# A change to a kernel

A Trainium2 kernel in Tile. Each change is traced through the code before it is run; then its result is given, and at the end why.

## The inputs

From the reference program:

~~~python
kernel_name = 'mk_adaln_ffn_d2_seqx_r8_e472f6'
~~~

The reference program's inputs, by name, type and shape:

~~~text
x: float32 [32, 128, 128]
cond_1024: float32 [32, 128]
L0_cond_gate_w: float32 [384, 4]
L0_cond_gate_b: float32 [4]
L0_cond_time_w: float32 [128, 8]
L0_cond_time_b: float32 [8]
L0_cond_ew1: float32 [4, 128, 512]
L0_cond_eb1: float32 [4, 512]
L0_cond_ew2: float32 [4, 512, 128]
L0_cond_eb2: float32 [4, 128]
L0_cond_sw1: float32 [128, 512]
L0_cond_sb1: float32 [512]
L0_cond_sw2: float32 [512, 128]
L0_cond_sb2: float32 [128]
L0_ffn_w_router: float32 [128, 8]
L0_ffn_w_gating: float32 [128, 8]
L0_ffn_w_gate: float32 [8, 128, 512]
L0_ffn_w_up: float32 [8, 128, 512]
L0_ffn_w_down: float32 [8, 512, 128]
L1_cond_W_router: float32 [8, 256]
L1_cond_router_bias: float32 [8]
L1_cond_s_w1: float32 [2, 256, 128]
L1_cond_s_w3: float32 [2, 256, 128]
L1_cond_s_w2: float32 [2, 128, 256]
L1_cond_r_w1: float32 [8, 128, 128]
L1_cond_r_w2: float32 [8, 128, 128]
L1_ffn_U1: float32 [128, 32]
L1_ffn_V1: float32 [32, 512]
L1_ffn_b1: float32 [512]
L1_ffn_U2: float32 [512, 32]
L1_ffn_V2: float32 [32, 128]
L1_ffn_b2: float32 [128]
~~~

## The kernel

This version passes the check below. Parts that the changes do not touch are left out, as marked.

~~~python
from contextlib import ExitStack
import numpy as np
import concourse.bass as bass
import concourse.tile as tile
from concourse import mybir
from concourse._compat import with_exitstack
F32 = mybir.dt.float32
I32 = mybir.dt.int32
BF16 = mybir.dt.bfloat16
AF = mybir.ActivationFunctionType
ALU = mybir.AluOpType
AX = mybir.AxisListType
P = 128
B, S, D = 32, 128, 128
BB = 4
TB = BB * S
NB = B // BB
SB = 4
NS = NB // SB
NT = B * S // P
H = 512
NC = H // P
E0, EF, E1 = 4, 8, 8
NHEAD = S // 3
NPROP = S - 2 * NHEAD
ORDER = np.r_[0:NHEAD, 2 * NHEAD : S, NHEAD : 2 * NHEAD]
NO_WRIST = (0, NHEAD + NPROP)
NO_HEAD = (NHEAD, S)
SEEN = ((0, S), NO_WRIST, NO_HEAD, (0, S))
NSEEN = float(NHEAD + NPROP)
NSLOT = 2 * B + E0
NPAIR = NSLOT // 2
PAIR = (("w1", H), ("w2", NC * D), ("mask", S), ("eb1", NC), ("eb2", 1))
COLS = (
    ("sb1", NC), ("sb2", 1), ("b1", NC), ("b2", 1),
    ("gate_w", 3 * E0), ("cond", B), ("time_w", 2 * E0), ("wr", 32), ("r1x", 32), ("r1t", E1),
    ("u1", 32), ("u2", NC * 32),
    ("slot", NSLOT), ("odd", B // 2), ("earlier", B), ("batch", 1),
)
COLS32 = (("v1", H), ("v2", D))
ROWS = (("gate_b", E0), ("time_b", 2 * E0), ("rbias", E1))
def columns(cols):
    out, at = {}, 0
    for name, n in cols:
        out[name] = slice(at, at + n)
        at += n
    return out, at
AT, NCOLS = columns(COLS)
AT32, NCOLS32 = columns(COLS32)
ATROW, NROW = columns(ROWS)
ATP, NPCOLS = columns(PAIR)
# ... lines 52 to 55 left out
):
    nc = tc.nc
    V = nc.vector
    cpool = ctx.enter_context(tc.tile_pool(name="const", bufs=1))
    wpool = ctx.enter_context(tc.tile_pool(name="weights", bufs=1))
    apool = ctx.enter_context(tc.tile_pool(name="acts", bufs=1))
    work = ctx.enter_context(tc.tile_pool(name="work", bufs=2))
    dram = ctx.enter_context(tc.tile_pool(name="dram", bufs=1, space=bass.MemoryType.DRAM))
    psum = ctx.enter_context(tc.tile_pool(name="psum", bufs=1, space=bass.MemoryType.PSUM))
    def mm_tile(name):
        return psum.tile([P, TB], F32, tag="mm", name=name, bufs=6)
    def y_tile(name):
        return psum.tile([P, TB], F32, tag="y", name=name, bufs=2)
    def const(shape, name, dtype=F32):
        return cpool.tile(shape, dtype, tag=name, name=name)
    par = const([P, NCOLS], "par")
    par32 = const([P, NCOLS32], "par32")
    rows = const([P, NROW], "rows")
    sw1_t = wpool.tile([P, H], F32, tag="sw1", name="sw1_t")
    sw2_t = wpool.tile([P, NC, D], F32, tag="sw2", name="sw2_t")
    wg_t = wpool.tile([P, EF, H], F32, tag="wg", name="wg_t")
    wu_t = wpool.tile([P, EF, H], F32, tag="wu", name="wu_t")
    wd_t = wpool.tile([P, EF, NC, D], F32, tag="wd", name="wd_t")
    xall = apool.tile([P, NB * TB], F32, tag="x", name="xall")
    c0all = apool.tile([P, NB * TB], F32, tag="c", name="c0all")
    xT = [xall[:, b * TB : (b + 1) * TB] for b in range(NB)]
    c0T = [c0all[:, b * TB : (b + 1) * TB] for b in range(NB)]
    ident = const([P, P], "ident")
    nc.scalar.dma_start(out=sw1_t, in_=sw1)
    nc.sync.dma_start(out=xT[0], in_=x[0])
    nc.scalar.dma_start(out=par, in_=packed)
    nc.sync.dma_start(out=xT[1], in_=x[1])
    nc.sync.dma_start(out=sw2_t, in_=sw2.rearrange("(c p) d -> p c d", p=P))
    for blk in range(2, NB):
        nc.sync.dma_start(out=xT[blk], in_=x[blk])
    nc.sync.dma_start(out=rows, in_=row.partition_broadcast(P))
    nc.sync.dma_start(out=ident, in_=eye)
# ... lines 93 to 98 left out
    downs_t = [work.tile([P, TB], F32, tag="fin", name=f"downs{i}", bufs=4) for i in range(3)]
    for to, w in zip(downs_t, (s_w2, r_w2[: E1 // 2], r_w2[E1 // 2 :])):
        n = w.shape[0]
        nc.sync.dma_start(out=to.rearrange("p (e f) -> p e f", e=n), in_=w.rearrange("e d f -> d e f"))
    def col(name, i=0, n=1):
        return par[:, AT[name].start + i : AT[name].start + i + n]
    ones = const([B, P], "ones")
    nc.gpsimd.memset(ones, 1.0)
    zero = const([P, D // 2], "zero", BF16)
    nc.gpsimd.memset(zero, 0.0)
    tri = const([P, E1, E1], "tri")
    nc.gpsimd.memset(tri, 0.0)
    for e in range(1, E1):
        nc.gpsimd.memset(tri[:, e, :e], 1.0)
    def batches(t):
        return t.rearrange("p (b t) -> p b t", b=BB)
    def top2(scores, n, T, E, tag):
        shape = [n, T, E, E]
        gt = work.tile(shape, F32, tag=f"gt{tag}", name=f"gt{tag}", bufs=1)
        eq = work.tile(shape, F32, tag=f"eq{tag}", name=f"eq{tag}", bufs=1)
        others = scores.unsqueeze(2).to_broadcast(shape)
        own = scores.unsqueeze(3).to_broadcast(shape)
        before = tri[:n, :E, :E].unsqueeze(1).to_broadcast(shape)
        V.tensor_tensor(gt, others, own, ALU.is_gt)
        V.tensor_tensor(eq, others, own, ALU.is_equal)
        V.tensor_tensor(eq, eq, before, ALU.mult)
        V.tensor_tensor(gt, gt, eq, ALU.add)
        rank = work.tile([n, T, E], F32, tag=f"rank{tag}", name=f"rank{tag}")
        V.tensor_reduce(rank, gt, AX.X, ALU.add)
        mask = work.tile([n, T, E], F32, tag=f"mask{tag}", name=f"mask{tag}")
        V.tensor_scalar(mask, rank, 1.5, None, ALU.is_lt)
        return mask
    def pipelined(units, up, down, after=None):
        held = up(*units[0])
        for i, unit in enumerate(units):
            nxt = up(*units[i + 1]) if i + 1 < len(units) else None
            down(*unit, held)
            if after is not None:
                after(*unit)
            held = nxt
# ... lines 139 to 141 left out
    full, hp, wp, head, prop, wrist = (const([P, B], n) for n in ("full", "hp", "wp", "hd", "pr", "wr"))
    def sums(blk):
        xb = batches(xT[blk])
        at = slice(blk * BB, (blk + 1) * BB)
        lo = 0
        for to, n in ((head, NHEAD), (prop, NPROP), (wrist, NHEAD)):
            V.tensor_reduce(to[:, at], xb[:, :, lo : lo + n], AX.X, ALU.add)
            lo += n
    between = {}
    def before(*point):
        for do in between.pop(point, ()):
            do()
    def by_columns(ps, w, x, n):
        for at in range(0, P, n):
            own = slice(at, at + n)
            nc.tensor.matmul(ps[own, :], lhsT=w[:, own], rhs=x, start=True, stop=True)
    fold = const([P, 4 + E1, 32], "fold")
    def fold_down():
        ps = mm_tile("fold_ps")
        downs = [t[:, i * P : (i + 1) * P] for t in downs_t for i in range(4)]
        for k, w in enumerate(downs):
            nc.tensor.matmul(ps[:, 32 * k : 32 * (k + 1)], lhsT=w, rhs=par[:, AT["u1"]], start=True, stop=True)
        flat = fold.rearrange("p k r -> p (k r)")
        V.tensor_scalar(flat[:, : 4 * 32], ps[:, : 4 * 32], 0.125, None, ALU.mult)
        V.tensor_scalar(flat[:, 4 * 32 :], ps[:, 4 * 32 : 12 * 32], 0.25, None, ALU.mult)
    def hidden(ps, h, rhs, w, bias, unit):
        for c in range(NC):
            before("up", *unit, c)
            nc.tensor.matmul(ps[c], lhsT=w[:, c * P : (c + 1) * P], rhs=rhs, start=True, stop=True)
            nc.scalar.activation(h[:, c, :], ps[c], AF.Gelu_apprx_tanh, bias=bias[:, c : c + 1])
    def project(w, h, n, name, unit=()):
        y = y_tile(name)
        for c in range(NC):
            before("down", *unit, c)
            nc.tensor.matmul(y[:, :n], lhsT=w[:, c, :], rhs=h[:, c, :n], start=(c == 0), stop=(c == NC - 1))
        return y
    FIRST = NB - 3
    def shared_up(blk):
        h = work.tile([P, NC, TB], F32, tag="h", name=f"hs0_{blk}", bufs=3)
        ps = [mm_tile(f"us_{blk}_{c}") for c in range(NC)]
        hidden(ps, h, xT[blk], sw1_t, col("sb1", 0, NC), ("s", blk))
        if blk < 2:
            for b in range(4 * blk, 4 * blk + 4):
                sums(b)
        return h
    def shared_down(blk, h):
        y = project(sw2_t, h, TB, f"ys_{blk}", ("s", blk))
        if blk >= FIRST:
            V.scalar_tensor_tensor(c0T[blk], y, col("sb2"), c0T[blk], ALU.add, ALU.add)
        else:
            V.tensor_scalar(c0T[blk], y, col("sb2"), None, ALU.add)
    gl = const([B, 1, E0], "gl")
    gl2 = gl.rearrange("p o e -> p (o e)")
    tsb = const([B, E1], "tsb")
    def cond_gates():
        V.tensor_tensor(hp, head, prop, ALU.add)
        V.tensor_tensor(wp, wrist, prop, ALU.add)
        V.tensor_tensor(full, hp, wrist, ALU.add)
        V.tensor_scalar(full, full, 1.0 / S, None, ALU.mult)
        V.tensor_scalar(hp, hp, 1.0 / NSEEN, None, ALU.mult)
        V.tensor_scalar(wp, wp, 1.0 / NSEEN, None, ALU.mult)
        gps = mm_tile("gate_ps")
        for i, agg in enumerate((full, hp, wp)):
            nc.tensor.matmul(
                gps[:B, :E0], lhsT=agg, rhs=col("gate_w", i * E0, E0), start=(i == 0), stop=(i == 2)
            )
        mps = mm_tile("mod_ps")
        nc.tensor.matmul(mps[:B, : 2 * E0], lhsT=sT, rhs=col("time_w", 0, 2 * E0), start=True, stop=True)
        tps = mm_tile("t_ps")
        nc.tensor.matmul(tps[:B, :E1], lhsT=cT, rhs=col("r1t", 0, E1), start=True, stop=True)
        V.tensor_copy(tsb, tps[:B, :E1])
        mod = const([B, 2 * E0], "mod")
        stat = const([B, 4], "stat")
        V.tensor_tensor(gl2, gps[:B, :E0], rows[:B, ATROW["gate_b"]], ALU.add)
        V.tensor_tensor(mod, mps[:B, : 2 * E0], rows[:B, ATROW["time_b"]], ALU.add)
        V.tensor_scalar(mod[:, :E0], mod[:, :E0], 1.0, None, ALU.add)
        V.tensor_tensor(gl2, gl2, mod[:, :E0], ALU.mult)
        V.tensor_tensor(gl2, gl2, mod[:, E0:], ALU.add)
        V.tensor_reduce(stat[:, 0:1], gl2, AX.X, ALU.max)
        V.tensor_scalar(gl2, gl2, stat[:, 0:1], None, ALU.subtract)
        nc.scalar.activation(gl2, gl2, AF.Exp)
        V.tensor_reduce(stat[:, 1:2], gl2, AX.X, ALU.add)
        V.reciprocal(stat[:, 2:3], stat[:, 1:2])
        V.tensor_scalar(gl2, gl2, stat[:, 2:3], None, ALU.mult)
        chosen = top2(gl, B, 1, E0, "c")
        V.tensor_tensor(gl, gl, chosen, ALU.mult)
        V.tensor_reduce(stat[:, 3:4], gl2, AX.X, ALU.add)
        V.tensor_scalar(stat[:, 3:4], stat[:, 3:4], 1e-08, None, ALU.add)
        V.reciprocal(stat[:, 2:3], stat[:, 3:4])
        V.tensor_scalar(gl2, gl2, stat[:, 2:3], None, ALU.mult)
        held["chosen"] = chosen.rearrange("p o e -> p (o e)")
    gate_of = const([P, NSLOT], "gate_of")
    batch_at = const([1, NSLOT], "batch_at", I32)
    expert_at = const([1, NPAIR + 2], "expert_at", I32)
    slot_sums = const([B, 2 * NSLOT + NPAIR], "slot_sums")
    def schedule():
        chosen = held["chosen"]
        ps = mm_tile("order_ps")
        earlier = par[:B, AT["earlier"]]
        nc.tensor.matmul(ps[:B, :E0], lhsT=earlier, rhs=chosen, start=True, stop=True)
        nc.tensor.matmul(ps[:B, E0 : 2 * E0], lhsT=ones[:, :B], rhs=chosen, start=True, stop=True)
        n = const([B, 2 * E0], "n")
        pos = const([B, E0], "pos")
        odd = const([B, E0, B // 2], "odd")
        V.tensor_copy(n, ps[:B, : 2 * E0])
        total = n[:, E0:]
        shape = [B, E0, B // 2]
        V.tensor_tensor(
            odd, total.unsqueeze(2).to_broadcast(shape),
            par[:B, AT["odd"]].unsqueeze(1).to_broadcast(shape), ALU.is_equal,
        )
        V.tensor_reduce(pos, odd, AX.X, ALU.add)
        V.tensor_tensor(total, total, pos, ALU.add)
        shape = [B, E0, E0]
        off = const(shape, "off")
        V.tensor_tensor(off, tri[:B, :E0, :E0], total.unsqueeze(1).to_broadcast(shape), ALU.mult)
        V.tensor_reduce(pos, off, AX.X, ALU.add)
        V.tensor_tensor(pos, pos, n[:, :E0], ALU.add)
        shape = [B, E0, NSLOT]
        at = work.tile(shape, F32, tag="gtr", name="at", bufs=1)
        part = work.tile(shape, F32, tag="eqr", name="part", bufs=1)
        sums = slot_sums
        V.tensor_tensor(
            at, pos.unsqueeze(2).to_broadcast(shape),
            par[:B, AT["slot"]].unsqueeze(1).to_broadcast(shape), ALU.is_equal,
        )
        V.tensor_tensor(at, at, chosen.unsqueeze(2).to_broadcast(shape), ALU.mult)
        V.tensor_tensor(part, at, gl2.unsqueeze(2).to_broadcast(shape), ALU.mult)
        V.tensor_reduce(sums[:, :NSLOT], part.rearrange("p e s -> p s e"), AX.X, ALU.add)
        V.tensor_reduce(sums[:, NSLOT : 2 * NSLOT], at.rearrange("p e s -> p s e"), AX.X, ALU.add)
        V.tensor_scalar(
            sums[:, NSLOT : 2 * NSLOT], sums[:, NSLOT : 2 * NSLOT], par[:B, AT["batch"]], None, ALU.mult
        )
        first = at.rearrange("p e (q t) -> p e t q", t=2)[:, :, 0, :]
        pairs = sums[:, 2 * NSLOT :]
        V.tensor_scalar(pairs, first[:, 1, :], float(P), None, ALU.mult)
        for e in range(2, E0):
            V.scalar_tensor_tensor(pairs, first[:, e, :], float(e * P), pairs, ALU.mult, ALU.add)
    def spread_slots():
        ps = mm_tile("slots_ps")
        n = slot_sums.shape[-1]
        nc.tensor.matmul(ps[:, :n], lhsT=ones, rhs=slot_sums, start=True, stop=True)
        V.tensor_copy(batch_at, ps[:1, NSLOT : 2 * NSLOT])
        V.tensor_copy(expert_at[:, :NPAIR], ps[:1, 2 * NSLOT : n])
        V.tensor_copy(expert_at[:, NPAIR:], ps[:1, n - 2 : n])
        V.tensor_copy(gate_of, ps[:, :NSLOT])
        for q in range(NW - 1):
            fetch(q)
        for q in range(AHEAD):
            gather(q)
    tl = const([P, B, E1], "tl")
    def spread_times():
        diag = const([B, B, E1], "diag")
        V.tensor_tensor(
            diag, tsb.unsqueeze(1).to_broadcast([B, B, E1]),
            ident[:B, :B].unsqueeze(2).to_broadcast([B, B, E1]), ALU.mult,
        )
        ps = mm_tile("tl_ps")
        n = B * E1
        nc.tensor.matmul(ps[:, :n], lhsT=ones, rhs=diag.rearrange("p a b -> p (a b)"), start=True, stop=True)
        V.tensor_copy(tl.rearrange("p a b -> p (a b)"), ps[:, :n])
    def registers(of, i, engine, top):
        return nc.values_load_multi_w_load_instructions(
            of[:, i : i + 4], engines=[engine], min_val=0, max_val=top,
            skip_runtime_bounds_check_because="sums of 0/1 times constants, within bounds by construction",
        )[1]
    weights, slots, batch = {}, {}, {}
    def fetch(q):
        if q % 4 == 0:
            batch["e"] = registers(expert_at, q, mybir.EngineType.SP, (E0 - 1) * P)
        w = wpool.tile([P, NPCOLS], F32, tag=f"w{q % NW}", name=f"w_{q}")
        nc.sync.dma_start(out=w, in_=experts[bass.ds(batch["e"][q % 4], P), :])
        weights[q] = w
    def gather(q):
        if q % 2 == 0:
            regs = registers(batch_at, 2 * q, mybir.EngineType.DVE, (B - 1) * S)
            batch[q], batch[q + 1] = regs[:2], regs[2:]
        x = work.tile([P, 2, S], F32, tag="bc", name=f"x_{q}", bufs=4)
        for i, at in enumerate(batch[q]):
            V.tensor_copy(x[:, i, :], xall[:, bass.ds(at, S)])
        slots[q] = x
    NW = 4
    AHEAD = 2
    def pair_up(q):
        if q + NW - 1 < NPAIR:
            fetch(q + NW - 1)
        if q + AHEAD < NPAIR:
            gather(q + AHEAD)
        w, x = weights[q], slots.pop(q)
        h = work.tile([P, NC, 2 * S], F32, tag="h", name=f"h0_{q}", bufs=3)
        ps = [mm_tile(f"u_{q}_{c}")[:, : 2 * S] for c in range(NC)]
        hidden(ps, h, x.rearrange("p s t -> p (s t)"), w[:, ATP["w1"]], w[:, ATP["eb1"]], ("p", q))
        return h
    def pair_down(q, h):
        w = weights.pop(q)
        y = project(w[:, ATP["w2"]].rearrange("p (c d) -> p c d", c=NC), h, 2 * S, f"y0_{q}")
        t = work.tile([P, 2, S], F32, tag="tmp", name=f"t0_{q}", bufs=3)
        V.scalar_tensor_tensor(
            t, y[:, : 2 * S].rearrange("p (s t) -> p s t", s=2), w[:, ATP["eb2"]],
            w[:, ATP["mask"]].unsqueeze(1).to_broadcast([P, 2, S]), ALU.add, ALU.mult,
        )
        for i, at in enumerate(batch.pop(q)):
            acc = c0all[:, bass.ds(at, S)]
            s = 2 * q + i
            V.scalar_tensor_tensor(acc, t[:, i, :], gate_of[:, s : s + 1], acc, ALU.mult, ALU.add)
    lg = const([P, NT, 2 * EF], "lg")
    def logits_ahead(name, w, src, sb):
        ps = mm_tile(f"{name}_ps{sb}")
        for j in range(SB):
            nc.tensor.matmul(ps[32 * j : 32 * (j + 1), :], lhsT=w, rhs=src[SB * sb + j], start=True, stop=True)
        t = work.tile([P, TB], F32, tag="lgT", name=f"{name}T{sb}", bufs=1)
        V.tensor_copy(t, ps)
        held[name, sb] = t
    def logits(name, w, src, sb):
        if (name, sb) not in held:
            logits_ahead(name, w, src, sb)
        t = held.pop((name, sb))
        back = mm_tile(f"{name}_b{sb}")
        for b in range(BB):
            nc.tensor.transpose(back[:, b * P : (b + 1) * P], t[:, b * S : (b + 1) * S], ident)
        return back.rearrange("p (b j r) -> p j b r", b=BB, j=SB)
    def of_sb(t, sb):
        return t[:, sb * SB * BB : (sb + 1) * SB * BB, :]
    def split(t):
        return t.rearrange("p (j b) e -> p j b e", b=BB)
    def gates_to_dram(kind, sb):
        gates, name = held.pop((kind, sb)), f"{kind}g{sb}"
        ps = mm_tile(f"{name}_ps")
        nc.tensor.transpose(ps[:, :P], gates.rearrange("p e b -> p (e b)"), ident)
        t = work.tile([P, P], F32, tag="gsb", name=f"{name}_sb", bufs=1)
        V.tensor_copy(t, ps[:, :P])
        d = dram.tile([P, P], F32, tag=name, name=name)
        nc.sync.dma_start(out=d, in_=t)
        in_dram[kind, sb] = d.rearrange("(g k b) t -> k g (b t)", g=2, k=4)
    def ffn_logits(sb):
        l = of_sb(lg, sb)
        V.tensor_copy(split(l), logits("lg", par[:, AT["wr"]], c0T, sb)[:, :, :, : 2 * EF])
        n = SB * BB
        groups = l.rearrange("p t (g e) -> p (t g) e", g=2)
        mx = work.tile([P, 2 * n], F32, tag="mx", name=f"mx{sb}", bufs=1)
        V.tensor_reduce(mx, groups, AX.X, ALU.max)
        V.tensor_tensor(groups, groups, mx.unsqueeze(2).to_broadcast([P, 2 * n, EF]), ALU.subtract)
        V.tensor_scalar(l[:, :, EF:], l[:, :, EF:], 10.0, None, ALU.mult)
    def ffn_gates(sb):
        l = of_sb(lg, sb)
        n = SB * BB
        groups = l.rearrange("p t (g e) -> p (t g) e", g=2)
        shape = [P, 2 * n, EF]
        mx = work.tile([P, 2 * n], F32, tag="mx", name=f"sm{sb}", bufs=1)
        cw = work.tile([P, n, EF], F32, tag="cw", name=f"cw{sb}", bufs=1)
        cwT = work.tile([P, EF, n], F32, tag="cwT", name=f"cwT{sb}", bufs=1)
        nc.scalar.activation(l, l, AF.Exp)
        V.tensor_reduce(mx, groups, AX.X, ALU.add)
        V.reciprocal(mx, mx)
        V.tensor_tensor(groups, groups, mx.unsqueeze(2).to_broadcast(shape), ALU.mult)
        V.tensor_tensor(cw, l[:, :, :EF], l[:, :, EF:], ALU.mult)
        V.tensor_reduce(mx[:, :n], cw, AX.X, ALU.add)
        V.tensor_scalar(mx[:, :n], mx[:, :n], 1e-09, None, ALU.add)
        V.reciprocal(mx[:, :n], mx[:, :n])
        V.tensor_tensor(
            cwT.rearrange("p e b -> p b e"), cw, mx[:, :n].unsqueeze(2).to_broadcast([P, n, EF]), ALU.mult
        )
        held["f", sb] = cwT
    def fetch_rows(blk):
        sb, j = divmod(blk, SB)
        t = work.tile([P, 2, TB], F32, tag="gT", name=f"fgT{blk}")
        for k in range(4):
            nc.sync.dma_start(
                out=t[32 * k : 32 * k + 1, :, :], in_=in_dram["f", sb][k : k + 1, :, j * TB : (j + 1) * TB]
            )
        return t
    held, in_dram, fgates = {}, {}, {}
    def first_rows():
        gates_to_dram("f", 0)
        fgates[0] = fetch_rows(0)
    between.update({
        ("up", "s", 2, 2): [cond_gates],
        ("up", "s", 3, 0): [schedule],
        ("down", "s", 2, 3): [spread_slots],
        ("down", "s", 3, 1): [spread_times],
        ("down", "s", FIRST, 2): [fold_down],
        ("up", "s", FIRST + 1, 2): [lambda: logits_ahead("lg", par[:, AT["wr"]], c0T, 0)],
        ("down", "s", FIRST, 0): [lambda: ffn_logits(0)],
        ("down", "s", FIRST, 3): [lambda: ffn_gates(0)],
        ("down", "s", FIRST + 1, 0): [first_rows],
    })
    L0 = {"s": (shared_up, shared_down), "p": (pair_up, pair_down)}
    units = [("s", b) for b in range(FIRST)] + [("p", q) for q in range(NPAIR)]
    units += [("s", b) for b in range(FIRST, NB)]
    for b in range(FIRST, NB):
        nc.gpsimd.memset(c0T[b], 0.0)
    pipelined(units, lambda k, i: L0[k][0](i), lambda k, i, h: L0[k][1](i, h))
    def spread(row, name):
        bc = work.tile([P, TB], F32, tag="bc", name=name, bufs=4)
        nc.gpsimd.partition_broadcast(bc, row)
        return bc
    def glu(ps_gate, ps_up, h, name):
        s = work.tile([P, TB], F32, tag="sg", name=name, bufs=4)
        nc.scalar.activation(s, ps_gate, AF.Silu)
        V.tensor_tensor(h, s, ps_up, ALU.mult)
    l1 = const([P, NT, E1], "l1")
    HALF = TB // 2
    a_sums = [wpool.tile([P, EF, 2, D // 2], F32, tag=f"w{i}", name=f"a_sum{i}") for i in range(3)]
    upper = slice(D // 2, D)
    lower = slice(0, D // 2)
    def a_quarters(e):
        w = wd_t[:, e]
        a11, a12, a21, a22 = (w[:, k, m] for m in (lower, upper) for k in (slice(0, 2), slice(2, 4)))
        s1, s2, s4 = (t[:, e] for t in a_sums)
        return a11, a12, a21, a22, s1, s2, s4
    def a_prepare(e):
        a11, a12, a21, a22, s1, s2, s4 = a_quarters(e)
        V.tensor_tensor(s1, a21, a22, ALU.add)
        V.tensor_tensor(s2, s1, a11, ALU.subtract)
        V.tensor_tensor(s4, a12, s2, ALU.subtract)
        V.tensor_tensor(a21, a11, a21, ALU.subtract)
    ffn_units = [(b, e) for b in range(NB) for e in range(EF)]
    gated, bcast, sums_of = {}, {}, {}
    def gate_ahead(i):
        if i < len(ffn_units):
            blk, e = ffn_units[i]
            g, k = divmod(e, 4)
            bcast[i] = spread(fgates[blk][32 * k : 32 * k + 1, g, :], f"fg_{blk}_{e}")
    def input_ahead(i):
        if i < len(ffn_units):
            blk, e = ffn_units[i]
            t = work.tile([P, TB], F32, tag="tmp", name=f"cg_{blk}_{e}", bufs=3)
            V.tensor_tensor(t, c0T[blk], bcast.pop(i), ALU.mult)
            gated[blk, e] = t
    def ffn_up(blk, e):
# ... lines 472 to 474 left out
        h = work.tile([P, NC, TB], F32, tag="h", name=f"hf_{blk}_{e}", bufs=3)
# ... lines 476 to 483 left out
        t = work.tile([P, 3, 2, HALF], F32, tag="bsum", name=f"t_{blk}_{e}", bufs=2)
# ... lines 485 to 506 left out
        def add(y, half, n, w, h, c, last):
            nc.tensor.matmul(
                y[half, n], lhsT=w[:, c, :], rhs=h[:, c, :], start=False, stop=(e == EF - 1 and last)
            )
        for y, n, low, up in ((ya, m0, (a11, b11), (s3, t3)), (ya, m1, (s2, t2), (a22, t4)), (yb, m0, (s1, t1), (s4, b22))):
# ... lines 512 to 518 left out
    def ffn_out(blk):
# ... lines 520 to 522 left out
        a = work.tile([P, TB], F32, tag="fin", name=f"ya_sb{blk}", bufs=4)
        b = work.tile([P, TB], F32, tag="fin", name=f"yb_sb{blk}", bufs=4)
        t = work.tile([P, TB], F32, tag="fin", name=f"yt_sb{blk}", bufs=4)
# ... lines 526 to 528 left out
        def common():
            V.tensor_tensor(a[lower, m1], a[lower, m1], a[lower, m0], ALU.add)
            V.tensor_tensor(b[lower, m0], b[lower, m0], a[lower, m1], ALU.add)
            nc.scalar.copy(t[upper, m0], a[lower, m1])
            nc.scalar.copy(t[upper, m1], b[lower, m0])
        def low():
            V.tensor_tensor(t[lower, m0], t[lower, m0], b[lower, m0], ALU.add)
            V.tensor_tensor(t[lower, m1], t[lower, m1], b[lower, m1], ALU.add)
            V.tensor_tensor(t[lower, m1], t[lower, m1], a[lower, m0], ALU.add)
            V.tensor_tensor(x[lower, m0], x[lower, m0], t[lower, m1], ALU.add)
            V.tensor_tensor(x[lower, m1], x[lower, m1], t[lower, m0], ALU.add)
        def high():
            V.tensor_tensor(a[upper, m1], a[upper, m0], a[upper, m1], ALU.subtract)
            V.tensor_tensor(t[upper, m0], t[upper, m0], a[upper, m1], ALU.add)
            V.tensor_tensor(t[upper, m1], t[upper, m1], a[upper, m0], ALU.add)
            V.tensor_tensor(x[upper, :], x[upper, :], t[upper, :], ALU.add)
        rest.extend([common, low, high])
    rest = []
    def l1_scores(sb):
        at = split(of_sb(l1, sb))
        V.tensor_tensor(at, logits("l1", par[:, AT["r1x"]], xT, sb)[:, :, :, :E1], split(of_sb(tl, sb)), ALU.add)
        nc.scalar.activation(of_sb(l1, sb), of_sb(l1, sb), AF.Sigmoid)
    def after_ffn(blk, e):
# ... lines 552 to 554 left out
        if (blk, e) == (0, 5):
            gates_to_dram("f", 1)
        if e == 4 and blk + 1 < NB:
            fgates[blk + 1] = fetch_rows(blk + 1)
        if (blk, e) == (SB, 4):
# ... lines 560 to 564 left out
    def route(sb):
        n = SB * BB
        s = of_sb(l1, sb)
        shape = [P, n, E1]
        sel = work.tile(shape, F32, tag="sel", name=f"sel{sb}", bufs=1)
        V.tensor_tensor(
            sel, s, rows[:, ATROW["rbias"]].unsqueeze(1).to_broadcast(shape), ALU.add
        )
        mask = top2(sel, P, n, E1, "r")
        d = work.tile([P, 4, n], F32, tag="den", name=f"den{sb}", bufs=1)
        g1 = work.tile([P, E1, n], F32, tag="cwT", name=f"g1_{sb}", bufs=1)
        V.tensor_tensor(sel, s, mask, ALU.mult)
        V.tensor_reduce(d[:, 0, :], sel, AX.X, ALU.add)
        V.tensor_scalar(d[:, 1, :], d[:, 0, :], 1e-09, None, ALU.is_gt)
        V.tensor_scalar(d[:, 2, :], d[:, 0, :], 1e-09, None, ALU.add)
        V.reciprocal(d[:, 2, :], d[:, 2, :])
        V.tensor_tensor(d[:, 2, :], d[:, 2, :], d[:, 1, :], ALU.mult)
        V.tensor_scalar(d[:, 3, :], d[:, 1, :], -0.5, 0.5, ALU.mult, ALU.add)
        V.tensor_tensor(sel, sel, d[:, 2, :].unsqueeze(2).to_broadcast(shape), ALU.mult)
        V.tensor_tensor(mask, mask, d[:, 3, :].unsqueeze(2).to_broadcast(shape), ALU.mult)
        V.tensor_tensor(g1.rearrange("p e b -> p b e"), sel, mask, ALU.add)
        held["r", sb] = g1
    sws_t = [wpool.tile([P, 2, 2, P], F32, tag=f"sw{i + 1}", name=f"sws{i}") for i in range(2)]
    rw1_t = wpool.tile([P, E1, P], F32, tag="w3", name="rw1_t")
    for to, w in zip(sws_t, (s_w1, s_w3)):
        nc.sync.dma_start(out=to.rearrange("p e c f -> p e (c f)"), in_=w.rearrange("e d f -> d e f"))
    nc.sync.dma_start(out=rw1_t, in_=r_w1.rearrange("e d f -> d e f"))
    x1T = xT
    gate_ahead(0)
    gate_ahead(1)
# ... lines 595 to 599 left out
    def into(y, w, h, first, last):
        for j in range(SB):
            nc.tensor.matmul(y[32 * j : 32 * (j + 1), :], lhsT=w, rhs=h[:, j, :], start=first, stop=last)
    def sh_up(sb, k):
        e, c = divmod(k, 2)
        h = work.tile([P, SB, TB], F32, tag="h", name=f"hs_{sb}_{k}", bufs=3)
        for j in range(SB):
            x = x1T[SB * sb + j]
            g, u = mm_tile(f"g1_{sb}_{k}_{j}"), mm_tile(f"u1_{sb}_{k}_{j}")
            by_columns(g, sws_t[0][:, e, c, :], x, 32)
            by_columns(u, sws_t[1][:, e, c, :], x, 32)
            glu(g, u, h[:, j, :], f"s1_{sb}_{k}_{j}")
        return h
    def sh_down(sb, k, h):
        into(low_p[sb], fold[:, k, :], h, k == 0, False)
    grows = [
        wpool.tile([P, 2, SB * TB], F32, tag=tag, name=f"grows{sb}") for sb, tag in enumerate(("wg", "wu"))
    ]
    def gate_rows(sb):
        for k in range(4):
            nc.sync.dma_start(out=grows[sb][32 * k : 32 * k + 1, :, :], in_=in_dram["r", sb][k : k + 1, :, :])
    def r_up(sb, e):
        h = work.tile([P, SB, TB], F32, tag="h", name=f"hr_{sb}_{e}", bufs=3)
        g, k = divmod(e, 4)
        for j in range(SB):
            gate = spread(grows[sb][32 * k : 32 * k + 1, g, j * TB : (j + 1) * TB], f"rg_{sb}_{e}_{j}")
            ps = mm_tile(f"ur_{sb}_{e}_{j}")
            by_columns(ps, rw1_t[:, e, :], x1T[SB * sb + j], 32)
            a = work.tile([P, TB], F32, tag="sg", name=f"ar_{sb}_{e}_{j}", bufs=4)
            nc.scalar.activation(a, ps, AF.Gelu)
            V.tensor_tensor(h[:, j, :], a, gate, ALU.mult)
        return h
    def r_down(sb, e, h):
        into(low_p[sb], fold[:, 2 * 2 + e, :], h, False, e == E1 - 1)
    def low_in(sb):
        t = work.tile([P, TB], F32, tag="pT", name=f"pT{sb}", bufs=1)
        V.tensor_copy(t, low_p[sb])
        held["p", sb] = t
    def low_up(sb, c):
        h = work.tile([P, SB, TB], F32, tag="h", name=f"hl_{sb}_{c}", bufs=3)
        at = AT32["v1"].start + c * P
        for j in range(SB):
            ps = mm_tile(f"ul_{sb}_{c}_{j}")
            own = slice(32 * j, 32 * (j + 1))
            nc.tensor.matmul(ps, lhsT=par32[own, at : at + P], rhs=held["p", sb][own, :], start=True, stop=True)
            nc.scalar.activation(h[:, j, :], ps, AF.Gelu_apprx_tanh, bias=col("b1", c))
        return h
    def low_down(sb, c, h):
        if c == 0:
            held["q", sb] = y_tile(f"q_ps{sb}")
        into(held["q", sb], col("u2", c * 32, 32), h, c == 0, c == NC - 1)
    def low_out(sb):
        q = work.tile([P, TB], F32, tag="lgT", name=f"qT{sb}", bufs=1)
        V.tensor_copy(q, held["q", sb])
        for j in range(SB):
            ps = mm_tile(f"o_ps{sb}_{j}")
            own = slice(32 * j, 32 * (j + 1))
            nc.tensor.matmul(ps, lhsT=par32[own, AT32["v2"]], rhs=q[own, :], start=True, stop=True)
            t = work.tile([P, TB], F32, tag="fin", name=f"fin{sb}_{j}", bufs=4)
            V.scalar_tensor_tensor(t, ps, col("b2"), x1T[SB * sb + j], ALU.add, ALU.add)
            queue = nc.sync if j % 2 == 0 else nc.scalar
            queue.dma_start(out=out[SB * sb + j], in_=t)
    STAGES = {"s": (sh_up, sh_down), "r": (r_up, r_down), "l": (low_up, low_down)}
    units = [("s", sb, k) for sb in range(NS) for k in range(4)]
# ... lines 664 to 669 left out
    def after(kind, sb, i):
# ... lines 671 to 675 left out
        if (kind, sb, i) == ("s", 1, 0):
            gates_to_dram("r", 1)
            gate_rows(1)
        if kind == "r" and i == E1 - 1:
            low_in(sb)
        if (kind, sb, i) == ("l", 0, NC - 1):
            low_out(0)
    def unit_up(kind, *at):
        return STAGES[kind][0](*at)
    def unit_down(kind, *at):
        STAGES[kind][1](*at)
    pipelined(units, unit_up, unit_down, after)
    low_out(1)
def kernel(**inputs):
    import concourse.bacc as bacc
    from concourse.bass_utils import run_bass_kernel_spmd
    a = {k: np.asarray(v) for k, v in inputs.items()}
    def by_partition(v):
        return v.reshape(-1, P).T
    def to_32(v):
        return np.pad(v, ((0, 0), (0, 32 - v.shape[1])))
    r_t = a["L1_cond_W_router"].T
    parts = {
        "sb1": by_partition(a["L0_cond_sb1"]),
        "sb2": by_partition(a["L0_cond_sb2"]),
        "b1": by_partition(a["L1_ffn_b1"]),
        "b2": by_partition(a["L1_ffn_b2"]),
        "gate_w": a["L0_cond_gate_w"].reshape(3, P, E0).transpose(1, 0, 2).reshape(P, 3 * E0),
        "cond": a["cond_1024"].T,
        "time_w": a["L0_cond_time_w"],
        "wr": to_32(np.concatenate([a["L0_ffn_w_router"], a["L0_ffn_w_gating"]], axis=1)),
        "r1x": to_32(r_t[:D]),
        "r1t": r_t[D:],
        "u1": a["L1_ffn_U1"],
        "u2": a["L1_ffn_U2"].reshape(NC, P, 32).transpose(1, 0, 2).reshape(P, NC * 32),
    }
    f = np.float32
    parts["slot"] = np.tile(np.arange(NSLOT, dtype=f), (P, 1))
    parts["odd"] = np.tile(np.arange(1, B, 2, dtype=f), (P, 1))
    parts["earlier"] = np.pad(np.triu(np.ones((B, B), f), 1), ((0, P - B), (0, 0)))
    parts["batch"] = np.arange(P, dtype=f)[:, None] * S
    mask = np.zeros((E0, 1, S), f)
    for e, (lo, hi) in enumerate(SEEN):
        mask[e, :, lo:hi] = 1.0
    pair = {
        "w1": a["L0_cond_ew1"],
        "w2": a["L0_cond_ew2"].reshape(E0, NC, P, D).transpose(0, 2, 1, 3).reshape(E0, P, NC * D),
        "mask": np.broadcast_to(mask, (E0, P, S)),
        "eb1": a["L0_cond_eb1"].reshape(E0, NC, P).transpose(0, 2, 1),
        "eb2": a["L0_cond_eb2"][:, :, None],
    }
    parts32 = {"v1": a["L1_ffn_V1"], "v2": a["L1_ffn_V2"]}
    partsrow = {
        "gate_b": a["L0_cond_gate_b"],
        "time_b": a["L0_cond_time_b"],
        "rbias": a["L1_cond_router_bias"],
    }
    ins = {
        "x": a["x"][:, ORDER].reshape(NB, BB, S, D).transpose(0, 3, 1, 2).reshape(NB, D, TB),
        "packed": np.concatenate([parts[n] for n, _ in COLS], axis=1),
        "packed32": np.concatenate([parts32[n] for n, _ in COLS32], axis=1),
        "row": np.concatenate([partsrow[n] for n, _ in ROWS]),
        "eye": np.eye(P, dtype=np.float32),
        "experts": np.concatenate([pair[n] for n, _ in PAIR], axis=2).reshape(E0 * P, NPCOLS),
        "sw1": a["L0_cond_sw1"],
        "sw2": a["L0_cond_sw2"],
# ... lines 742 to 752 left out
    for name, v in ins.items():
        v = np.ascontiguousarray(v)
        arrays[f"in_{name}"] = v
        args.append(
            nc.dram_tensor(f"in_{name}", v.shape, mybir.dt.from_np(v.dtype), kind="ExternalInput").ap()
        )
    args.append(nc.dram_tensor("out_0", (NB, D, TB), F32, kind="ExternalOutput").ap())
# ... lines 760 to 765 left out
~~~

## The check

Each version is built for the chip and then run in the instruction-level simulator with its race detector on. The run must end, and the outputs must be finite and agree with the reference within bounds. A version can fail by a data race, a semaphore race, a deadlock, NaN or inf, wrong values, a read of memory that it has not written, or a refusal by the build. The simulator fills memory that was never written with NaN and refuses most reads of bytes that still belong to an earlier tile. Tile gives a tile its slot at its first write; tiles of one tag take their slots in the order in which the code first writes them, while other ready work may be reordered; a deadlock over slots is found when the kernel is built.

## Change 1, to the kernel above

~~~diff
--- before.py
+++ after.py
@@ -26,9 +26,11 @@
 ORDER = np.r_[0:NHEAD, 2 * NHEAD : S, NHEAD : 2 * NHEAD]
 NO_WRIST = (0, NHEAD + NPROP)
 NO_HEAD = (NHEAD, S)
-SEEN = ((0, S), NO_WRIST, NO_HEAD, (0, S))
-NSEEN = float(NHEAD + NPROP)
-NSLOT = 2 * B + E0
+EXPERTS = (0, 3, 1, 2)
+SEEN = ((0, S), (0, S), NO_WRIST, NO_HEAD)
+NFULL = 2
+NSEEN = NHEAD + NPROP
+NSLOT = 2 * B + E0 + 2
 NPAIR = NSLOT // 2
 PAIR = (("w1", H), ("w2", NC * D), ("mask", S), ("eb1", NC), ("eb2", 1))
 COLS = (
@@ -76,8 +78,8 @@
     wg_t = wpool.tile([P, EF, H], F32, tag="wg", name="wg_t")
     wu_t = wpool.tile([P, EF, H], F32, tag="wu", name="wu_t")
     wd_t = wpool.tile([P, EF, NC, D], F32, tag="wd", name="wd_t")
-    xall = apool.tile([P, NB * TB], F32, tag="x", name="xall")
-    c0all = apool.tile([P, NB * TB], F32, tag="c", name="c0all")
+    xall = apool.tile([P, NB * TB + NHEAD], F32, tag="x", name="xall")
+    c0all = apool.tile([P, NB * TB + NHEAD], F32, tag="c", name="c0all")
     xT = [xall[:, b * TB : (b + 1) * TB] for b in range(NB)]
     c0T = [c0all[:, b * TB : (b + 1) * TB] for b in range(NB)]
     ident = const([P, P], "ident")
@@ -110,9 +112,15 @@
     nc.gpsimd.memset(tri, 0.0)
     for e in range(1, E1):
         nc.gpsimd.memset(tri[:, e, :e], 1.0)
+    tri0 = const([P, E0, E0], "tri0")
+    nc.gpsimd.memset(tri0, 0.0)
+    for e in range(E0):
+        for j in range(E0):
+            if EXPERTS[j] < EXPERTS[e]:
+                nc.gpsimd.memset(tri0[:, e, j : j + 1], 1.0)
     def batches(t):
         return t.rearrange("p (b t) -> p b t", b=BB)
-    def top2(scores, n, T, E, tag):
+    def top2(scores, n, T, E, tag, tri):
         shape = [n, T, E, E]
         gt = work.tile(shape, F32, tag=f"gt{tag}", name=f"gt{tag}", bufs=1)
         eq = work.tile(shape, F32, tag=f"eq{tag}", name=f"eq{tag}", bufs=1)
@@ -164,28 +172,23 @@
         flat = fold.rearrange("p k r -> p (k r)")
         V.tensor_scalar(flat[:, : 4 * 32], ps[:, : 4 * 32], 0.125, None, ALU.mult)
         V.tensor_scalar(flat[:, 4 * 32 :], ps[:, 4 * 32 : 12 * 32], 0.25, None, ALU.mult)
-    def hidden(ps, h, rhs, w, bias, unit):
-        for c in range(NC):
-            before("up", *unit, c)
-            nc.tensor.matmul(ps[c], lhsT=w[:, c * P : (c + 1) * P], rhs=rhs, start=True, stop=True)
-            nc.scalar.activation(h[:, c, :], ps[c], AF.Gelu_apprx_tanh, bias=bias[:, c : c + 1])
-    def project(w, h, n, name, unit=()):
-        y = y_tile(name)
-        for c in range(NC):
-            before("down", *unit, c)
-            nc.tensor.matmul(y[:, :n], lhsT=w[:, c, :], rhs=h[:, c, :n], start=(c == 0), stop=(c == NC - 1))
-        return y
     FIRST = NB - 3
     def shared_up(blk):
         h = work.tile([P, NC, TB], F32, tag="h", name=f"hs0_{blk}", bufs=3)
         ps = [mm_tile(f"us_{blk}_{c}") for c in range(NC)]
-        hidden(ps, h, xT[blk], sw1_t, col("sb1", 0, NC), ("s", blk))
+        for c in range(NC):
+            before("up", "s", blk, c)
+            nc.tensor.matmul(ps[c], lhsT=sw1_t[:, c * P : (c + 1) * P], rhs=xT[blk], start=True, stop=True)
+            nc.scalar.activation(h[:, c, :], ps[c], AF.Gelu_apprx_tanh, bias=col("sb1", c))
         if blk < 2:
             for b in range(4 * blk, 4 * blk + 4):
                 sums(b)
         return h
     def shared_down(blk, h):
-        y = project(sw2_t, h, TB, f"ys_{blk}", ("s", blk))
+        y = y_tile(f"ys_{blk}")
+        for c in range(NC):
+            before("down", "s", blk, c)
+            nc.tensor.matmul(y, lhsT=sw2_t[:, c, :], rhs=h[:, c, :], start=(c == 0), stop=(c == NC - 1))
         if blk >= FIRST:
             V.scalar_tensor_tensor(c0T[blk], y, col("sb2"), c0T[blk], ALU.add, ALU.add)
         else:
@@ -198,8 +201,8 @@
         V.tensor_tensor(wp, wrist, prop, ALU.add)
         V.tensor_tensor(full, hp, wrist, ALU.add)
         V.tensor_scalar(full, full, 1.0 / S, None, ALU.mult)
-        V.tensor_scalar(hp, hp, 1.0 / NSEEN, None, ALU.mult)
-        V.tensor_scalar(wp, wp, 1.0 / NSEEN, None, ALU.mult)
+        V.tensor_scalar(hp, hp, 1.0 / float(NSEEN), None, ALU.mult)
+        V.tensor_scalar(wp, wp, 1.0 / float(NSEEN), None, ALU.mult)
         gps = mm_tile("gate_ps")
         for i, agg in enumerate((full, hp, wp)):
             nc.tensor.matmul(
@@ -223,7 +226,7 @@
         V.tensor_reduce(stat[:, 1:2], gl2, AX.X, ALU.add)
         V.reciprocal(stat[:, 2:3], stat[:, 1:2])
         V.tensor_scalar(gl2, gl2, stat[:, 2:3], None, ALU.mult)
-        chosen = top2(gl, B, 1, E0, "c")
+        chosen = top2(gl, B, 1, E0, "c", tri0)
         V.tensor_tensor(gl, gl, chosen, ALU.mult)
         V.tensor_reduce(stat[:, 3:4], gl2, AX.X, ALU.add)
         V.tensor_scalar(stat[:, 3:4], stat[:, 3:4], 1e-08, None, ALU.add)
@@ -232,8 +235,10 @@
         held["chosen"] = chosen.rearrange("p o e -> p (o e)")
     gate_of = const([P, NSLOT], "gate_of")
     batch_at = const([1, NSLOT], "batch_at", I32)
-    expert_at = const([1, NPAIR + 2], "expert_at", I32)
-    slot_sums = const([B, 2 * NSLOT + NPAIR], "slot_sums")
+    expert_at = const([1, NPAIR + 1], "expert_at", I32)
+    n_full = const([1, 1], "n_full", I32)
+    nc.gpsimd.memset(expert_at, 0)
+    slot_sums = const([B, 2 * NSLOT + NPAIR + 1], "slot_sums")
     def schedule():
         chosen = held["chosen"]
         ps = mm_tile("order_ps")
@@ -252,6 +257,7 @@
         )
         V.tensor_reduce(pos, odd, AX.X, ALU.add)
         V.tensor_tensor(total, total, pos, ALU.add)
+        V.tensor_scalar(total[:, NFULL - 1 : NFULL], total[:, NFULL - 1 : NFULL], 2.0, None, ALU.add)
         shape = [B, E0, E0]
         off = const(shape, "off")
         V.tensor_tensor(off, tri[:B, :E0, :E0], total.unsqueeze(1).to_broadcast(shape), ALU.mult)
@@ -269,29 +275,31 @@
         V.tensor_tensor(part, at, gl2.unsqueeze(2).to_broadcast(shape), ALU.mult)
         V.tensor_reduce(sums[:, :NSLOT], part.rearrange("p e s -> p s e"), AX.X, ALU.add)
         V.tensor_reduce(sums[:, NSLOT : 2 * NSLOT], at.rearrange("p e s -> p s e"), AX.X, ALU.add)
-        V.tensor_scalar(
-            sums[:, NSLOT : 2 * NSLOT], sums[:, NSLOT : 2 * NSLOT], par[:B, AT["batch"]], None, ALU.mult
-        )
+        starts = sums[:, NSLOT : 2 * NSLOT]
+        V.tensor_scalar(starts, starts, par[:B, AT["batch"]], None, ALU.mult)
+        V.scalar_tensor_tensor(starts, at[:, E0 - 1, :], float(NO_HEAD[0]), starts, ALU.mult, ALU.add)
         first = at.rearrange("p e (q t) -> p e t q", t=2)[:, :, 0, :]
-        pairs = sums[:, 2 * NSLOT :]
+        pairs = sums[:, 2 * NSLOT : 2 * NSLOT + NPAIR]
         V.tensor_scalar(pairs, first[:, 1, :], float(P), None, ALU.mult)
         for e in range(2, E0):
             V.scalar_tensor_tensor(pairs, first[:, e, :], float(e * P), pairs, ALU.mult, ALU.add)
+        V.tensor_reduce(sums[:, 2 * NSLOT + NPAIR :], total[:, :NFULL], AX.X, ALU.add)
     def spread_slots():
         ps = mm_tile("slots_ps")
         n = slot_sums.shape[-1]
         nc.tensor.matmul(ps[:, :n], lhsT=ones, rhs=slot_sums, start=True, stop=True)
         V.tensor_copy(batch_at, ps[:1, NSLOT : 2 * NSLOT])
-        V.tensor_copy(expert_at[:, :NPAIR], ps[:1, 2 * NSLOT : n])
-        V.tensor_copy(expert_at[:, NPAIR:], ps[:1, n - 2 : n])
+        V.tensor_copy(expert_at[:, :NPAIR], ps[:1, 2 * NSLOT : 2 * NSLOT + NPAIR])
+        V.tensor_scalar(n_full, ps[:1, n - 1 : n], 0.5 / B, None, ALU.mult)
         V.tensor_copy(gate_of, ps[:, :NSLOT])
+        batch["full"] = registers(n_full, 0, mybir.EngineType.PE, NPAIR, 1)[0]
         for q in range(NW - 1):
             fetch(q)
         for q in range(AHEAD):
             gather(q)
     tl = const([P, B, E1], "tl")
     def spread_times():
-        diag = const([B, B, E1], "diag")
+        diag = work.tile([B, B, E1], F32, tag="pT", name="diag", bufs=1)
         V.tensor_tensor(
             diag, tsb.unsqueeze(1).to_broadcast([B, B, E1]),
             ident[:B, :B].unsqueeze(2).to_broadcast([B, B, E1]), ALU.mult,
@@ -300,9 +308,9 @@
         n = B * E1
         nc.tensor.matmul(ps[:, :n], lhsT=ones, rhs=diag.rearrange("p a b -> p (a b)"), start=True, stop=True)
         V.tensor_copy(tl.rearrange("p a b -> p (a b)"), ps[:, :n])
-    def registers(of, i, engine, top):
+    def registers(of, i, engine, top, n=4):
         return nc.values_load_multi_w_load_instructions(
-            of[:, i : i + 4], engines=[engine], min_val=0, max_val=top,
+            of[:, i : i + n], engines=[engine], min_val=0, max_val=top,
             skip_runtime_bounds_check_because="sums of 0/1 times constants, within bounds by construction",
         )[1]
     weights, slots, batch = {}, {}, {}
@@ -314,7 +322,8 @@
         weights[q] = w
     def gather(q):
         if q % 2 == 0:
-            regs = registers(batch_at, 2 * q, mybir.EngineType.DVE, (B - 1) * S)
+            n = min(4, NSLOT - 2 * q)
+            regs = registers(batch_at, 2 * q, mybir.EngineType.DVE, (B - 1) * S + NO_HEAD[0], n)
             batch[q], batch[q + 1] = regs[:2], regs[2:]
         x = work.tile([P, 2, S], F32, tag="bc", name=f"x_{q}", bufs=4)
         for i, at in enumerate(batch[q]):
@@ -322,28 +331,62 @@
         slots[q] = x
     NW = 4
     AHEAD = 2
-    def pair_up(q):
+    def pair_loads(q):
         if q + NW - 1 < NPAIR:
             fetch(q + NW - 1)
         if q + AHEAD < NPAIR:
             gather(q + AHEAD)
-        w, x = weights[q], slots.pop(q)
-        h = work.tile([P, NC, 2 * S], F32, tag="h", name=f"h0_{q}", bufs=3)
-        ps = [mm_tile(f"u_{q}_{c}")[:, : 2 * S] for c in range(NC)]
-        hidden(ps, h, x.rearrange("p s t -> p (s t)"), w[:, ATP["w1"]], w[:, ATP["eb1"]], ("p", q))
-        return h
-    def pair_down(q, h):
+        h = work.tile([P, NC, 2, S], F32, tag="h", name=f"h0_{q}", bufs=3)
+        ps = [mm_tile(f"u_{q}_{c}")[:, : 2 * S].rearrange("p (s t) -> p s t", s=2) for c in range(NC)]
+        return h, ps, slots.pop(q)
+    def pair_up(q, ps, x, n):
+        for c in range(NC):
+            w = weights[q][:, ATP["w1"]][:, c * P : (c + 1) * P]
+            nc.tensor.matmul(ps[c][:, :, :n], lhsT=w, rhs=x[:, :, :n], start=True, stop=True)
+    def pair_act(q, ps, h):
+        bias = weights[q][:, ATP["eb1"]]
+        for c in range(NC):
+            nc.scalar.activation(h[:, c], ps[c], AF.Gelu_apprx_tanh, bias=bias[:, c : c + 1])
+    def pair_sum(q):
+        return y_tile(f"y0_{q}")[:, : 2 * S].rearrange("p (s t) -> p s t", s=2)
+    def pair_down(q, y, h, n):
+        w = weights[q][:, ATP["w2"]].rearrange("p (c d) -> p c d", c=NC)
+        for c in range(NC):
+            nc.tensor.matmul(
+                y[:, :, :n], lhsT=w[:, c, :], rhs=h[:, c, :, :n], start=(c == 0), stop=(c == NC - 1)
+            )
+    def pair_out(q, y):
         w = weights.pop(q)
-        y = project(w[:, ATP["w2"]].rearrange("p (c d) -> p c d", c=NC), h, 2 * S, f"y0_{q}")
         t = work.tile([P, 2, S], F32, tag="tmp", name=f"t0_{q}", bufs=3)
         V.scalar_tensor_tensor(
-            t, y[:, : 2 * S].rearrange("p (s t) -> p s t", s=2), w[:, ATP["eb2"]],
-            w[:, ATP["mask"]].unsqueeze(1).to_broadcast([P, 2, S]), ALU.add, ALU.mult,
+            t, y, w[:, ATP["eb2"]], w[:, ATP["mask"]].unsqueeze(1).to_broadcast([P, 2, S]), ALU.add, ALU.mult
         )
         for i, at in enumerate(batch.pop(q)):
             acc = c0all[:, bass.ds(at, S)]
             s = 2 * q + i
             V.scalar_tensor_tensor(acc, t[:, i, :], gate_of[:, s : s + 1], acc, ALU.mult, ALU.add)
+    def all_pairs(h_shared, last_shared, next_up):
+        h, ps, x = pair_loads(0)
+        pair_up(0, ps, x, S)
+        pair_act(0, ps, h)
+        shared_down(last_shared, h_shared)
+        for q in range(1, NPAIR):
+            h_next, ps, x = pair_loads(q)
+            y = pair_sum(q - 1)
+            with tc.If(batch["full"] > q) as cond:
+                pair_up(q, ps, x, S)
+                pair_down(q - 1, y, h, S)
+            with cond.Else():
+                pair_up(q, ps, x, NSEEN)
+                pair_down(q - 1, y, h, NSEEN)
+            pair_act(q, ps, h_next)
+            pair_out(q - 1, y)
+            h = h_next
+        nxt = shared_up(next_up)
+        y = pair_sum(NPAIR - 1)
+        pair_down(NPAIR - 1, y, h, S)
+        pair_out(NPAIR - 1, y)
+        return nxt
     lg = const([P, NT, 2 * EF], "lg")
     def logits_ahead(name, w, src, sb):
         ps = mm_tile(f"{name}_ps{sb}")
@@ -425,12 +468,19 @@
         ("down", "s", FIRST, 3): [lambda: ffn_gates(0)],
         ("down", "s", FIRST + 1, 0): [first_rows],
     })
-    L0 = {"s": (shared_up, shared_down), "p": (pair_up, pair_down)}
-    units = [("s", b) for b in range(FIRST)] + [("p", q) for q in range(NPAIR)]
-    units += [("s", b) for b in range(FIRST, NB)]
-    for b in range(FIRST, NB):
-        nc.gpsimd.memset(c0T[b], 0.0)
-    pipelined(units, lambda k, i: L0[k][0](i), lambda k, i, h: L0[k][1](i, h))
+    nc.gpsimd.memset(c0all[:, FIRST * TB :], 0.0)
+    nc.gpsimd.memset(xall[:, NB * TB :], 0.0)
+    h = shared_up(0)
+    for b in range(1, FIRST):
+        nxt = shared_up(b)
+        shared_down(b - 1, h)
+        h = nxt
+    h = all_pairs(h, FIRST - 1, FIRST)
+    for b in range(FIRST + 1, NB):
+        nxt = shared_up(b)
+        shared_down(b - 1, h)
+        h = nxt
+    shared_down(NB - 1, h)
     def spread(row, name):
         bc = work.tile([P, TB], F32, tag="bc", name=name, bufs=4)
         nc.gpsimd.partition_broadcast(bc, row)
@@ -570,7 +620,7 @@
         V.tensor_tensor(
             sel, s, rows[:, ATROW["rbias"]].unsqueeze(1).to_broadcast(shape), ALU.add
         )
-        mask = top2(sel, P, n, E1, "r")
+        mask = top2(sel, P, n, E1, "r", tri)
         d = work.tile([P, 4, n], F32, tag="den", name=f"den{sb}", bufs=1)
         g1 = work.tile([P, E1, n], F32, tag="cwT", name=f"g1_{sb}", bufs=1)
         V.tensor_tensor(sel, s, mask, ALU.mult)
@@ -695,14 +745,15 @@
     def to_32(v):
         return np.pad(v, ((0, 0), (0, 32 - v.shape[1])))
     r_t = a["L1_cond_W_router"].T
+    order = list(EXPERTS)
     parts = {
         "sb1": by_partition(a["L0_cond_sb1"]),
         "sb2": by_partition(a["L0_cond_sb2"]),
         "b1": by_partition(a["L1_ffn_b1"]),
         "b2": by_partition(a["L1_ffn_b2"]),
-        "gate_w": a["L0_cond_gate_w"].reshape(3, P, E0).transpose(1, 0, 2).reshape(P, 3 * E0),
+        "gate_w": a["L0_cond_gate_w"].reshape(3, P, E0)[:, :, order].transpose(1, 0, 2).reshape(P, 3 * E0),
         "cond": a["cond_1024"].T,
-        "time_w": a["L0_cond_time_w"],
+        "time_w": a["L0_cond_time_w"].reshape(P, 2, E0)[:, :, order].reshape(P, 2 * E0),
         "wr": to_32(np.concatenate([a["L0_ffn_w_router"], a["L0_ffn_w_gating"]], axis=1)),
         "r1x": to_32(r_t[:D]),
         "r1t": r_t[D:],
@@ -716,18 +767,18 @@
     parts["batch"] = np.arange(P, dtype=f)[:, None] * S
     mask = np.zeros((E0, 1, S), f)
     for e, (lo, hi) in enumerate(SEEN):
-        mask[e, :, lo:hi] = 1.0
+        mask[e, :, : hi - lo] = 1.0
     pair = {
-        "w1": a["L0_cond_ew1"],
-        "w2": a["L0_cond_ew2"].reshape(E0, NC, P, D).transpose(0, 2, 1, 3).reshape(E0, P, NC * D),
+        "w1": a["L0_cond_ew1"][order],
+        "w2": a["L0_cond_ew2"][order].reshape(E0, NC, P, D).transpose(0, 2, 1, 3).reshape(E0, P, NC * D),
         "mask": np.broadcast_to(mask, (E0, P, S)),
-        "eb1": a["L0_cond_eb1"].reshape(E0, NC, P).transpose(0, 2, 1),
-        "eb2": a["L0_cond_eb2"][:, :, None],
+        "eb1": a["L0_cond_eb1"][order].reshape(E0, NC, P).transpose(0, 2, 1),
+        "eb2": a["L0_cond_eb2"][order][:, :, None],
     }
     parts32 = {"v1": a["L1_ffn_V1"], "v2": a["L1_ffn_V2"]}
     partsrow = {
-        "gate_b": a["L0_cond_gate_b"],
-        "time_b": a["L0_cond_time_b"],
+        "gate_b": a["L0_cond_gate_b"][order],
+        "time_b": a["L0_cond_time_b"].reshape(2, E0)[:, order].reshape(2 * E0),
         "rbias": a["L1_cond_router_bias"],
     }
     ins = {
~~~

### Trace

1. Hunks in order.
- Constants: `EXPERTS = (0,3,1,2)`, new `SEEN`, `NFULL = 2`. With NHEAD = 42 and NPROP = 44, NSEEN = 86. NSLOT goes 68→70 and NPAIR 34→35.
- `xall`, `c0all` gain 42 columns (4138).
- `tri0` [128,4,4] is added and `top2` takes `tri` as an argument.
- `hidden` and `project` are inlined into `shared_up` and `shared_down`.
- `float(NSEEN)`; `top2(..., tri0)`.
- `expert_at` stays [1,36] and gains a memset; `n_full` is new; `slot_sums` becomes [32,176].
- `schedule`: +2 on `total[:,1:2]`, a 42 offset for the last expert, a count column.
- `spread_slots`: writes `n_full` and loads it to a PE register.
- `diag` moves to `work`, tag "pT".
- `registers` takes `n`; `gather` clips it.
- The pair stages are split. `all_pairs` uses `tc.If`/`Else` with widths 128 or 86 on tags "mm" (6 slots), "y" (2), "h" (3).
- The driver loop is rewritten, with two tail memsets.
- Host: experts permuted, mask left-aligned.

2. Slot count. The totals sum to 64, so the number of odd totals is even and padding is at most 4. Adding 2 gives at most 70 = NSLOT, so the largest `pos` is 69. `par[:, AT["slot"]]` follows NSLOT. The odd table `arange(1, B, 2)` covers 1..31, and the +2 is added after that test. `ps[:, :176]` fits in 512 columns. The counts agree.

3. `n_full`. The reduce gives T0+T1+2 on each of 32 rows. The `ones` matmul sums them to 32·(T0+T1+2), and `0.5 / B` leaves F+1, where F = (T0+T1)/2 is the number of full pairs. The value is an exact integer, at most 35. It is written to SBUF as I32 from a PSUM read on VectorE, which is legal. It is written in `spread_slots` at ("down","s",2,3), before `all_pairs`.

4. Does the branch give the right width? `If(full > q)` holds for q ≤ F and `Else` for q ≥ F+1. In `Else`, `pair_up(q)` and `pair_down(q-1)` have q−1 ≥ F. Pair F is the empty pair (gate 0, start 0, expert 0), and later pairs are narrow or empty. No full pair is ever cut, so the widths are right by design.

5. Indices.
- `fetch` loads registers at q = 0,4,…,32. The last read is `expert_at[:, 32:36]`, and column 35 is covered by `nc.gpsimd.memset(expert_at, 0)`.
- `gather(34)` has n = min(4, 70−68) = 2, giving `batch[34]` two registers.
- The largest start is 31·128+42 = 4010, and 4010+128 = 4138 is the new width.
- The tails are written by `memset(xall[:, NB * TB :])` and `memset(c0all[:, FIRST * TB :])`.
All accesses stay in bounds.

6. Values. The offset expert sees tokens 42..127 as window columns 0..85. The mask is 1 there and 0 on 86..127, which overlap the next batch and add 0 if finite. `tri0[e,j]` is 1 where the original index of j is lower, so ties break as before. `off` keeps `tri` for the new slot order. The host permutes gate weights, time weights and expert arrays consistently. No mismatch is found.

7. Order of c0 writes. `pair_out(0)` first appears at q = 1, after `shared_down(4, h_shared)` writes block 4. Blocks 5..7 are zeroed and later added to. The hooks ("up","s",6,2) and ("down","s",5,·) still follow `pair_out(34)`, because `shared_up(6)` is traced after `all_pairs` returns. The sequence matches the old pipeline.

8. Slots.
- "h": at trip q, `h` (q−1) and `h_next` are live. At entry, hs0_4 and h0_0 are live. That is at most 2 of 3.
- "mm": trip q needs 4 of 6. The tiles of trip q−1 are released by `pair_act(q-1)`, traced before the `If` and independent of it.
- "y": y(q−1) is written in trip q while y(q−2) waits on `pair_out(q-2)`, also traced earlier. That is 2 of 2.
- "pT": `diag` is finished in `spread_times`, long before `pT{sb}`.
No cycle appears among the printed lines. The `If` condition register is on PE only, and both bodies hold only matmuls. How the builder allots a tile first written in two branches is not printed.

9. Who writes what `pair_act` reads? Each trip makes fresh tiles `u_{q}_{c}`. In `Else` the only write is `nc.tensor.matmul(ps[c][:, :, :n], ...)` with n = 86, so columns 0..85 and 128..213. After the branch, `nc.scalar.activation(h[:, c], ps[c], ...)` reads the full view, columns 0..255. Columns 86..127 and 214..255 of `u_q_c` are never written under that name. The Trainium skill, PSUM — Partial Sum Buffer, states that a first matmul clears only the written-bits and that unwritten bytes keep their old data. Those bytes therefore belong to the earlier "mm" tile in that bank.

10. By hand, with F = 16 as an example. Trips 1..16 take `If` and write 256 columns. Trip 17 takes `Else`. Its `u_17_0` takes one of six banks, last owned by an earlier full-width tile such as `u_15_*` or `u_16_*`. `pair_act(17)` with c = 0 reads column 86, left by that tile. The content is finite, but the simulator refuses this read of bytes that still belong to an earlier tile.

11. The same fault follows in `pair_out`. At trip 17, `pair_down(16, y, h, NSEEN)` writes `y[:, :, :86]` of fresh tile `y0_16`. Then `V.scalar_tensor_tensor(t, y, ...)` reads all 128 columns per slot. The mask zeroes the result but the read still happens, on bytes left by `y0_14`. This read comes from VectorE after the same `Else` block, so either it or the read in step 10 is met first. Both are of the same kind.

12. Is `Else` ever taken? It needs F+1 ≤ 34, so F ≤ 33. The unpadded counts of the two full experts sum to at most 64, and F is at most 32: both even, or both odd at most 31+31+2 = 64. So F+1 ≤ 33 and trip 34 always takes `Else`. The stale read occurs for any input.

13. Space. Per partition, `xall` and `c0all` add 2·168 B. `tri0` adds 64 B, the slot arrays a few dozen bytes, and `diag` leaves `const` (−1024 B) for the existing 2 KiB "pT" slot. The net change is negative. The "h" tile [128,4,2,128] is no larger than before. Each pair matmul's output is a 3-D view inside one bank, with both operands starting at partition 0.

14. Not printed: parts of `after`, `after_ffn`, `ffn_down`, `ffn_out`, `ffn_up` and `kernel`. The findings do not rest on them.

15. Weighing. Arithmetic, bounds and slot counts close. The certain fault on every schedule is the full-width read of partly written PSUM tiles after an `Else` trip: `ps[c]` in `pair_act` and `y` in `pair_out`. A build refusal or slot deadlock tied to tiles first written inside `If`/`Else` would come earlier, but no printed line establishes one. The forecast is that the build succeeds and the simulator stops at the first narrow pair on a read of another tile's bytes.

Verdict before the run: it reads memory that it has not written, or goes out of bounds (chance of passing: 10 in 100).

### Result

The version read memory that it had not written, or went out of bounds.

~~~text
RuntimeError: Attempt to read data for psum tensor u_19_0_1213 (id: 126) accessed memory that's potentially conflicting with
  - u_17_2_1134 (line 68, id: 118)
~~~

## Trying a fix

Steps 9 and 10 found it: `u_19_0` is the narrow tile, `u_17_2` its bank's former owner. Step 11's `y` needs the same. A repair must write columns 86 to 127 of both; zeroing them before `tc.If` keeps the branch on PE and the narrow matmuls.

~~~diff
--- before.py
+++ after.py
@@ -374,4 +374,6 @@
             h_next, ps, x = pair_loads(q)
             y = pair_sum(q - 1)
+            for part in (*ps, y):
+                V.memset(part[:, :, NSEEN:], 0.0)
             with tc.If(batch["full"] > q) as cond:
                 pair_up(q, ps, x, S)
~~~

Every column that `pair_act` and `pair_out` read is now written in its own tile: by the matmul or by the memset. A wide matmul overwrites the zeros, and a narrow start clears written-bits, not data. Tiles now take their slots at the memset, whose wait is on earlier `pair_act` and `pair_out` work, so no slot cycle appears. The remaining risks are semaphore waits around the branch and a value fault in later pairs that the stop hid. Chance of passing: 80 in 100.

The patched version passed the check.

The patched version passed, so the stop at `pair_act` is gone; it was not run on a chip. The patch cures the fault and keeps both widths. It adds five VectorE writes on wide trips too, where nothing needs them. Writing the columns was not the only possible repair, as "must write" has it: narrowing every later read to the written columns would also avoid the refusal. Not every memset waits "on earlier `pair_act` and `pair_out` work": `y0_0` takes the slot of `ys_3`, freed by `shared_down`. No run tested the `y` memset alone.

## Why change 1 failed

The deciding rule is the simulator's: it refuses most reads of bytes that still belong to an earlier tile, an activation's among them, whatever mask follows. The original kernel was protected because its matmul wrote the whole view that was read.

On a chip likely only the checker objects (not run). Here the unwritten bytes are earlier matmul results, and what derives from them is unused or multiplied by a zero mask or zero gate.

The trace in hindsight. Step 9 decided it, setting the 86-column write against the full-width read in `pair_act`; step 12 showed that `Else` always runs.

Step 12's case split leaves out one odd and one even count. The padded sum is then at most 63 + 1 = 64, so its bound on F still holds.

The failing result settles step 11's choice: the `ps[c]` read came before the `y` read. It also settles the doubt of steps 8 and 15: the build accepted tiles first written inside `If`/`Else`. In the patched version the memset before the branch is the first write of the tiles of trips 1 to 34. Step 10's F = 16 was an assumed example; the message points to F = 18. Step 11 is wrong that the mask zeroes the result in its example: `y0_16` there is the empty pair, which takes expert 0 and its mask of ones, so only the zero gate removes the result. The patched version's pass shows no fault of counts, widths, indices or values on the drawn inputs.

To carry over. When a change narrows what is written into a fresh tile, on any path, compare that slice with every later read of the tile, including reads after a branch. A mask or zero gate applied afterwards does not remove the read.
